# A change to a kernel

A Trainium2 kernel in raw Bass. Each change is traced through the code before it is run; then its result is given, and at the end why.

## The inputs

From the reference program:

~~~python
kernel_name = 'mk_xattn_seq_d2_seqx_r4_23e115'
~~~

The reference program's inputs, by name, type and shape:

~~~text
x: float32 [4, 512, 512]
ctx_1024: float32 [4, 1024, 256]
pos_1xS: int32 [1, 512]
mask_BxS_ik0: int32 [4, 512]
L0_xattn_W_mem: float32 [512, 256]
L0_xattn_W_gate: float32 [512, 1024]
L0_xattn_b_gate: float32 [512]
L0_xattn_norm_w: float32 [512]
L1_xattn_ln_in_w: float32 [512]
L1_xattn_ln_post_attn_w: float32 [512]
L1_xattn_ln_post_cross_w: float32 [512]
L1_xattn_v_qkv: float32 [512, 1536]
L1_xattn_l_qkv: float32 [512, 1536]
L1_xattn_v_dense: float32 [512, 512]
L1_xattn_l_dense: float32 [512, 512]
L1_xattn_cq_w: float32 [512, 256]
L1_xattn_ckv_w: float32 [256, 512]
L1_xattn_cdense_w: float32 [256, 512]
L1_xattn_v_gate: float32 [512, 1376]
L1_xattn_v_up: float32 [512, 1376]
L1_xattn_v_down: float32 [1376, 512]
L1_xattn_l_gate: float32 [512, 1376]
L1_xattn_l_up: float32 [512, 1376]
L1_xattn_l_down: float32 [1376, 512]
~~~

## The kernel

This version passes the check below. Parts that the changes do not touch are left out, as marked.

~~~python
from contextlib import ExitStack
import concourse.bass as bass
from concourse import mybir
F32 = mybir.dt.float32
F32R = mybir.dt.float32r
BF16 = mybir.dt.bfloat16
I32 = mybir.dt.int32
ALU = mybir.AluOpType
ACT = mybir.ActivationFunctionType
AX = mybir.AxisListType
P = 128
BANK = 512
EPS = 1e-6
class Lane:
    def __init__(self, engine, sem):
        self.engine, self.sem, self.count, self.passed = engine, sem, 0, {}
    def wait(self, *after):
        for sem, value in marks(after):
# ... lines 19 to 21 left out
    def do(self, emit, *after):
        self.wait(*after)
        self.count += 1
        emit(self.engine).then_inc(self.sem, 1)
        return (self.sem, self.count)
    def dma(self, port, out, in_, *after):
        self.wait(*after)
        port.count += 16
        self.engine.dma_start(out, in_).then_inc(port.sem, 16)
        return (port.sem, port.count)
# ... lines 32 to 42 left out
class Slot:
    def __init__(self, view, port=None):
        self.view, self.port, self.freed = view, port, []
class Ring:
    def __init__(self, slots):
        self.slots, self.next = slots, 0
    def take(self):
        slot = self.slots[self.next % len(self.slots)]
        self.next += 1
        return slot
    def skip_to_multiple(self, n):
        self.next = -(-self.next // n) * n
def f32(ap):
    return ap.bitcast(F32)
# ... lines 57 to 61 left out
def gemm(out, passes):
    def emit(e):
        for i, (lhsT, rhs) in enumerate(passes):
            last = e.matmul(out, lhsT, rhs, start=(i == 0), stop=(i == len(passes) - 1))
        return last
    return emit
def xattn_block(nc, dims, ins, const, out):
    B, T, D, E, M, NH, I = (dims[k] for k in ("B", "T", "D", "E", "M", "NH", "I"))
    HD, CC = D // NH, E
    CHD = CC // NH
    DT, TT, ET, MT = D // P, T // P, E // P, M // P
    assert T == BANK and D == BANK and M == 2 * BANK and HD == 32 and CHD == 16
    GH = P // HD
    L0_SCALE, SELF_SCALE, CROSS_SCALE = D ** -0.5, HD ** -0.5, CHD ** -0.5
    top = ExitStack()
    def sem(name):
        return top.enter_context(nc.semaphore(name))
    pe = Lane(nc.tensor, sem("pe_done"))
    act = Lane(nc.scalar, sem("act_done"))
    dve = Lane(nc.vector, sem("dve_done"))
    pool = Lane(nc.gpsimd, sem("pool_done"))
    sp = Lane(nc.sync, sem("sp_done"))
    all_ports = []
    def on_pool(emit, *after):
        return pool.do(emit, *after, (pool.sem, pool.count) if pool.count else None)
    def port(name):
        all_ports.append(Port(sem(name)))
        return all_ports[-1]
    def alloc(ctx, name, shape, dt=F32):
        return ctx.enter_context(nc.sbuf_tensor(name, shape, dt))
    def ring(ctx, name, n, shape, dt=F32, dma=False):
        return Ring([Slot(alloc(ctx, f"{name}{i}", shape, dt), port(f"{name}{i}_dma") if dma else None)
                     for i in range(n)])
    def pair(ctx, name, shape):
        return alloc(ctx, name + "_hi", shape, F32R), alloc(ctx, name + "_lo", shape, F32R)
# ... lines 97 to 104 left out
    def split(src, hi, lo, *after, copier=None):
        if copier is None:
            m_hi = act.do(lambda e: e.activation(hi, src, ACT.Copy), *after)
        else:
            m_hi = copier(hi, src, *after)
        m_lo = dve.do(lambda e: e.tensor_tensor(lo, src, f32(hi), ALU.subtract), *after, m_hi)
        return [m_hi, m_lo]
    hT = alloc(top, "hT", [P, B, DT, T])
# ... lines 113 to 121 left out
    VEXP, LEXP = 0, 1
    c_port = port("const_dma")
    for dst, src in ((ident[:, :], const["ident"]), (mean_w[:, :], const["mean_w"]),
# ... lines 125 to 129 left out
        consts = sp.dma(c_port, dst, src)
    eps_set = dve.do(lambda e: e.memset(eps_col[:, :], EPS))
    self_qk = nc.dram_tensor("self_qk", [B, 2, DT, 2, P, T], F32, kind="Internal").ap()
    self_v = nc.dram_tensor("self_v", [B, TT, P, D], F32, kind="Internal").ap()
    cross_k = nc.dram_tensor("cross_k", [B, ET, 2, P, M], F32, kind="Internal").ap()
    cross_v = nc.dram_tensor("cross_v", [B, MT, P, CC], F32, kind="Internal").ap()
    cross_q = nc.dram_tensor("cross_q", [B, ET, 2, P, T], F32, kind="Internal").ap()
    def norm_buffers(ctx, name, n=1, squares=2):
        return {"sq": ring(ctx, name + "_sq", squares, [P, T]), "rstd": ring(ctx, name + "_rstd", n, [P, T])}
    def square_sum(src, buf, *after):
        total = buf["rstd"].take()
        for t in range(DT):
            dst = buf["sq"].take() if t else total
            m = act.do(lambda e: e.activation(dst.view[:, :], src[:, t, :], ACT.Square), *after, dst.freed)
            if t == 0:
                added = m
            else:
                added = dve.do(lambda e: e.tensor_tensor(total.view[:, :], total.view[:, :], dst.view[:, :],
                                                         ALU.add), m, added)
                dst.freed = [added]
        return total, added
    def norm_rstd(total, ready, banks):
        bank = banks.take()
        m = pe.do(gemm(bank.view, [(mean_w[:, :], total.view[:, :])]), ready, bank.freed, consts)
        m = act.do(lambda e: e.activation(total.view[:, :], bank.view, ACT.Sqrt, bias=eps_col[:, 0:1]), m, eps_set)
        bank.freed = [m]
        return total, dve.do(lambda e: e.reciprocal(total.view[:, :], total.view[:, :]), m)
    def scaled(dst, src, norm, t, r, *after):
# ... lines 158 to 163 stand in the diff
            s = staging.take()
            rows, src = source(i)
            m = sp.dma(s.port, s.view[0:rows, 0:width], src, s.freed)
            raw = s.view[0:rows, 0:width]
            ms = split(raw, w[0][0:rows, i, 0:width], w[1][0:rows, i, 0:width], m)
            s.freed = ms
            out.append(ms)
        return out
    def pick(dst, mask, kl, ml, kv, mv, *after):
        m = act.do(lambda e: e.activation(dst, kl.view, ACT.Copy), ml, *after)
        kl.freed = [m]
        m = dve.do(lambda e: e.copy_predicated(dst, mask.bitcast(mybir.dt.uint16), kv.view), m, mv)
        kv.freed = [m]
        return m
    def bank_ring(first, n, width=1):
        return Ring([Slot(psum[:, first + i * width:first + (i + 1) * width, :] if width > 1 else psum[:, first + i, :])
# ... lines 180 to 182 left out
    every = slice(None)
    until_b = top.enter_context(ExitStack())
    cos = alloc(until_b, "cos", [P, T])
    sin = alloc(until_b, "sin", [P, T])
    turn_r = alloc(until_b, "turn_r", [P, P], F32R)
    is_v_row = alloc(until_b, "is_v_row", [P, B * TT, 1], BF16)
    with ExitStack() as ph:
        wm = pair(ph, "wm", [P, DT, E])
        wmT = pair(ph, "wmT", [P, ET, D])
        wgT = pair(ph, "wgT", [P, DT, D])
        wc = pair(ph, "wc", [P, ET, D])
        ckv = pair(ph, "ckv", [P, ET, 2 * CC])
        banks = bank_ring(0, 8)
        def load_x(b):
            h_ready[b] = sp.dma(port(f"x{b}_dma"), hT[:, b, :, :], ins["xT"][b].rearrange("(t p) n -> p t n", p=P))
        load_x(0)
        with ExitStack() as setup:
# ... lines 200 to 225 left out
            m1 = dve.do(lambda e: e.memset(picked[:, VEXP, :, T - 1:T], 0.0))
            m2 = dve.do(lambda e: e.tensor_tensor(picked[:, VEXP, :, 0:T - 1], types_f[:, :, 0:T - 1],
# ... lines 228 to 233 left out
            cols = ins["mask_cols"].rearrange("p (b t) -> p b t", b=B)
# ... lines 235 to 238 left out
            m1 = dve.do(lambda e: e.tensor_scalar(f1[:, :, :], this[:, :, :], 1.0, None, ALU.is_equal), ma)
            m2 = dve.do(lambda e: e.tensor_scalar(f2[:, :, :], following[:, :, :], 1.0, None, ALU.is_equal), mb, mc)
# ... lines 241 to 272 left out
        probs = ring(ph, "probs", 1, [P, M])
# ... lines 274 to 280 left out
        ready = {}
# ... lines 282 to 284 left out
        def take_memT(b):
            ready["memT"] = []
            for f in range(ET):
                for half in range(2):
                    s = mem_in.take()
                    cols = slice(half * T, (half + 1) * T)
# ... lines 291 to 293 left out
        def take_mem(b):
            ready["mem"] = []
            for quarter in range(4):
                s = mem_in.take()
                tiles = slice(quarter * MT // 4, (quarter + 1) * MT // 4)
                src = ins["ctx"][b].rearrange("(t p) e -> p t e", p=P)[:, tiles, :]
# ... lines 300 to 310 left out
        def cross_keys(b, i, half):
            cols = slice(half * BANK, (half + 1) * BANK)
# ... lines 313 to 327 left out
        def scores(qt):
            banks.skip_to_multiple(2)
            at = banks.next % 8
# ... lines 331 to 336 left out
            st, p = stat.take(), probs.take()
# ... lines 338 to 348 left out
        def turn_probs(qt, p, ready_p):
            out = []
            for half in range(2):
                k = banks.take()
                def emit(e):
                    for j in range(4):
                        at = (4 * half + j) * P
                        last = e.transpose(k.view[:, j * P:(j + 1) * P], p.view[:, at:at + P], ident[:, :])
                    return last
                turned = pe.do(emit, ready_p, k.freed)
                dst = slice(4 * half, 4 * half + 4), slice(qt * P, (qt + 1) * P)
# ... lines 360 to 369 left out
        for b in range(B):
# ... lines 371 to 393 left out
            for i in range(ET):
                k = banks.take()
                m = pe.do(gemm(k.view, products([(T_(mem, every, t, slice(i * P, i * P + P)),
                                                  T_(probsT, every, t, every)) for t in range(MT)])),
                          ready["mem"], free["probsT_in"], k.freed)
                k.freed = split(k.view, qT[0][:, i, :], qT[1][:, i, :], m, scored)
                a_ready += [k.freed]
            free["probsT"] = free["mem"] = [m]
            for f in range(DT):
                fcols = slice(f * P, (f + 1) * P)
                kz, kc = banks.take(), banks.take()
# ... lines 405 to 409 left out
                m = dve.do(lambda e: e.tensor_tensor(g.view[:, :], kz.view, zx[:, f, :], ALU.add),
                           mz, ready["zx"], g.freed)
# ... lines 412 to 417 left out
                h_ready[b] = dve.do(lambda e: e.tensor_tensor(hT[:, b, f, :], hT[:, b, f, :], g.view[:, :],
                                                              ALU.add), m, h_ready[b])
                g.freed = [h_ready[b]]
            free["qT"] = [mc]
            def finish_norm(b, total, m):
                r, m = norm_rstd(total, m, banks)
                for f in range(DT):
                    h_ready[b] = scaled(hT[:, b, f, :], hT[:, b, f, :], 0, f, r, m)
                r.freed = [h_ready[b]]
            rms = (b, *square_sum(hT[:, b, :, :], nb, h_ready[b]))
        finish_norm(*rms)
        barrier()
    with ExitStack() as ph:
        W3 = 3 * D
        wv = pair(ph, "wv_qkv", [P, DT, W3])
        wl = pair(ph, "wl_qkv", [P, DT, W3])
# ... lines 434 to 440 stand in the diff
        prod = ring(ph, "prod", 1, [P, T])
        qk_out = Ring([Slot(pair(ph, f"qk{i}", [P, T]), port(f"qk{i}_dma")) for i in range(2)])
        v_out = ring(ph, "sv_out", 1, [P, D], dma=True)
        w_ready = {}
        def load_part(part):
            cols = slice(part * D, (part + 1) * D)
            for x, w, name in ((LEXP, wl, "l_qkv"), (VEXP, wv, "v_qkv")):
                w_ready[x, part] = []
                for t in range(DT):
                    s = staging.take()
                    m = sp.dma(s.port, s.view[:, :], ins[name][t * P:(t + 1) * P, cols], s.freed)
                    s.freed = split(s.view[:, :], w[0][:, t, cols], w[1][:, t, cols], m)
                    w_ready[x, part] += [s.freed]
# ... lines 454 to 466 stand in the diff
            for expert, w in ((LEXP, wl), (VEXP, wv)):
                k = banks.take()
                pairs = [(T_(w, every, t, wcols), T_(x.view, every, t, xcols)) for t in range(DT)]
                m = pe.do(gemm(k.view, products([(c, a) for a, c in pairs] if rows else pairs)),
                          x.ready, w_ready[expert, part], k.freed)
                out.append((k, m))
            return out
        def rotate(b, part, f, s, hl, ms):
            kr = banks.take()
            mr = pe.do(gemm(kr.view, [(turn_r[:, :], hl.view[1][:, :]), (turn_r[:, :], hl.view[0][:, :])]),
                       ms, kr.freed)
            hl.freed = [mr]
            p = prod.take()
            m1 = dve.do(lambda e: e.tensor_tensor(s.view[:, :], s.view[:, :], cos[:, :], ALU.mult), ms)
            m2 = dve.do(lambda e: e.tensor_tensor(p.view[:, :], kr.view, sin[:, :], ALU.mult), mr, p.freed)
            kr.freed = [m2]
            m = on_pool(lambda e: e.tensor_tensor(s.view[:, :], s.view[:, :], p.view[:, :], ALU.add), m1, m2)
            p.freed = [m]
            o = qk_out.take()
            s.freed = split(s.view[:, :], o.view[0][:, :], o.view[1][:, :], m, o.freed)
            sp.dma(o.port, self_qk[b, part, f, 0, :, :], f32(o.view[0][:, :]), s.freed)
            o.freed = [sp.dma(o.port, self_qk[b, part, f, 1, :, :], f32(o.view[1][:, :]))]
# ... lines 489 to 491 left out
        for b in range(B):
            for i in range(2 * DT):
                part, f = divmod(i, DT)
                (kl, ml), (kv, mv) = expert_banks(x, slice(part * D + f * P, part * D + (f + 1) * P), every, part,
# ... lines 496 to 498 left out
                s = raw.take()
                m = pick(s.view[:, :], picked[:, VEXP, b, :], kl, ml, kv, mv, s.freed)
                hl = raw_hl.take()
                turning = (b, part, f, s, hl, split(s.view[:, :], hl.view[0][:, :], hl.view[1][:, :], m, hl.freed))
                if b == 0 and i in (1, 4):
                    load_part(1 + i // 4)
                if b + 1 < B and i == 4:
                    following_x = normed(b + 1)
            for t in range(TT):
                (kl, ml), (kv, mv) = expert_banks(x, slice(2 * D, W3), slice(t * P, (t + 1) * P), 2, True)
                if t == 0:
                    rotate(*turning)
                    turning = None
                s = v_out.take()
                mask = is_v_row[:, b * TT + t, :].to_broadcast([P, D])
                m = pick(s.view[:, :], mask, kl, ml, kv, mv, s.freed)
                s.freed = [sp.dma(s.port, self_v[b, t, :, :], s.view[:, :], m)]
            x.freed = [mv]
            x = following_x
# ... lines 518 to 526 stand in the diff
            st = stage[g]
            h, c = divmod(unit, chunks)
            s = score_sets.take()
            m = pe.do(set_views["row"](s, st, h, row_blocks[c]), st["loaded"], s.freed)
            s.freed = [dve.do(lambda e: e.tensor_reduce(
                st["max"].view[:, h * TT + col:h * TT + col + 1], view, AX.X, ALU.max), m, st["max"].freed)
                for col, view in set_views["maxima"](s, row_blocks[c])]
            st["maxed"] += s.freed
        def maxima_to_rows(g):
            st = stage[g]
            k = misc.take()
            n = G * TT
            m = pe.do(lambda e: e.transpose(k.view[0:n, 0:P], st["max"].view[:, 0:n], ident[:, :]),
                      st["maxed"], k.freed)
            st["max"].freed = [m]
            neg = bufs["neg"].take()
            m1 = dve.do(lambda e: e.tensor_scalar(neg.view[0][0:n, :], k.view[0:n, 0:P], -1.0, None, ALU.mult),
                        m, neg.freed)
            m2 = dve.do(lambda e: e.scalar_tensor_tensor(out=neg.view[1][0:n, :], in0=k.view[0:n, 0:P], scalar=-1.0,
                                                         in1=f32(neg.view[0][0:n, :]), op0=ALU.mult,
                                                         op1=ALU.subtract), m1)
            k.freed = [m1, m2]
            for part in range(2):
                row = f32(st["q"].view[neg_rows + part:neg_rows + part + 1, :, :]).rearrange(
                    "o h (t n) -> o (h t) n", n=P)
                st["neg_in"] = sp.dma(neg.port, row, f32(neg.view[part][0:n, :]), m1, m2)
            neg.freed = [st["neg_in"]]
        def exps(g, unit):
            st = stage[g]
            h, c = divmod(unit, chunks)
# ... lines 557 to 567 stand in the diff
            first = h % heads_per_out == 0 and c == 0
            last = h % heads_per_out == heads_per_out - 1 and c == chunks - 1
            if first:
                st["acc"] = accs.take()
# ... lines 572 to 597 stand in the diff
                yield
            m = dve.do(lambda e: e.tensor_tensor(ctx.view[:, :], ctx.view[:, :], sums.view[:, :], ALU.mult), ms)
            sums.freed = [m]
            yield from finish(n, ctx, m)
        def start(g):
# ... lines 603 to 610 stand in the diff
            turning, due = due, []
            while rows_done < min(groups * units, rows_by(n)):
                rows_of(*divmod(rows_done, units))
                rows_done += 1
                if rows_done % units == 0:
                    (due if rows_done > n + units else turning).append(rows_done // units - 1)
# ... lines 617 to 622 stand in the diff
                done, at, *operands = waiting.pop(0)
                m = values(done, at, *operands)
                if at == units - 1:
                    stage[done]["v_done"](m)
                for tasks in (side, closing):
                    for task in tasks[:1]:
                        if next(task, "over") == "over":
                            tasks.remove(task)
        drain(closing)
        drain(side)
    def drain(tasks):
        while tasks:
            for _ in tasks.pop(0):
                pass
    def stack(ctx, name, width, n_rows):
        return alloc(ctx, name, [n_rows, 4, width], F32R)
    with ExitStack() as ph:
        NEG = 3 * HD
        wdv, wdl = pair(ph, "wdv", [P, DT, D]), pair(ph, "wdl", [P, DT, D])
        q_ring = Ring([Slot(stack(ph, f"sq{i}", T, P)) for i in range(3)])
        k_ring = Ring([Slot(stack(ph, f"sk{i}", T, P)) for i in range(3)])
        for r_, n_ in ((q_ring, "sq"), (k_ring, "sk")):
            for i, s in enumerate(r_.slots):
                s.ports = [port(f"{n_}{i}_{j}_dma") for j in range(3)]
        VW = 2 * HD
        VEND = TT * NH * VW
        v_ring = ring(ph, "sv", 2, [P, VEND + VW])
        v_rows = ring(ph, "sv_rows", 1, [P, D], dma=True)
        bufs = {"max": ring(ph, "smax", 3, [P, 4 * TT]),
                "neg": Ring([Slot(pair(ph, f"sneg{i}", [4 * TT, P]), port(f"sneg{i}_dma")) for i in range(2)]),
                "probs": ring(ph, "sprobs", 3, [P, 1280]),
                "sums": ring(ph, "ssums", 2, [P, T]), "ctx": ring(ph, "sctx", 2, [P, T])}
        xs = pair(ph, "cx", [P, DT, T])
        xe = ring(ph, "cxe", 2, [P, T], dma=True)
        for s in k_ring.slots:
# ... lines 658 to 660 left out
        for vs in v_ring.slots:
# ... lines 662 to 667 left out
        state = {}
        def load_group(g):
            b, f = divmod(g, DT)
            q, k = q_ring.take(), k_ring.take()
            ms = []
            for s, part, order in ((q, 0, (0, 1, 0)), (k, 1, (0, 0, 1))):
                for j, hl in enumerate(order):
                    src = self_qk[b, part, f, hl, :, :].rearrange("(h r) t -> r h t", h=GH)
                    ms.append(sp.dma(s.ports[j], f32(s.view[j * HD:(j + 1) * HD, :, :]), src, s.freed))
            def v_lhs(h, t):
                head = f * GH + h
                at = (t * NH + head) * VW
                return vs.view[:, at:at + P]
            def v_done(m):
                if f == DT - 1:
                    vs.freed = [m]
            vs, v_ready = values_of(b, f)
            return {"q": q, "k": k, "loaded": ms, "v_lhs": v_lhs, "v_ready": v_ready, "v_done": v_done}
        def values_of(b, f):
            if f == 0:
                vs = v_ring.take()
                vms = []
                for t in range(TT):
                    r_ = v_rows.take()
                    m = sp.dma(r_.port, r_.view[:, :], self_v[b, t, :, :], r_.freed)
                    dst = vs.view[:, t * NH * VW:(t + 1) * NH * VW].rearrange("p (h w) -> p h w", w=VW)[:, :, 0:HD]
                    src = r_.view[:, :].rearrange("p (h w) -> p h w", w=HD)
                    vms.append(on_pool(lambda e, dst=dst, src=src: e.tensor_copy(dst, src), m, vs.freed))
                    r_.freed = vms[-1:]
                state["v"] = vs, vms
            return state["v"]
        def flat(s):
            return s.view.rearrange("p a n -> p (a n)")
        def row_scores(s, st, h, blocks):
            def emit(e):
                for i in blocks:
                    n = P * (i + 1)
                    at = at_of[n]
# ... lines 706 to 708 left out
                    last = e.matmul(o[:, at + n - P:at + n], ident16[:, :], causal[:, 0, :], start=False, stop=True,
                                    skip_group_check=True)
                return last
            return emit
        def col_scores(s, st, h, blocks):
            def emit(e):
                for j in blocks:
                    n = T - P * j
                    at = at_of[n]
# ... lines 718 to 720 left out
                    last = e.matmul(o[:, at:at + P], ident16[:, :], causal[:, 1, :], start=False, stop=True,
                                    skip_group_check=True)
# ... lines 723 to 728 left out
        def pv_blocks(blocks):
            return [(j, slice(j * P, T), slice(at_of[T - j * P], at_of[T - j * P] + T - j * P)) for j in blocks]
        xs_free, xs_ready, side = [], {}, []
        def finish(n, ctx, m):
            b, f = divmod(n, DT)
            yield
            if f == 0:
                drain(side)
            ctx.freed = split(ctx.view[:, :], xs[0][:, f, :], xs[1][:, f, :], m, xs_free)
            xs_ready.setdefault(b, []).append(ctx.freed)
            if f == DT - 1:
                side.append(dense(b))
        def dense(b):
            for f in range(DT):
                yield
                both = []
                for w, w_ready in ((wdl, wdl_ready), (wdv, wdv_ready)):
                    k = outs.take()
                    pairs = [(T_(w, every, t, slice(f * P, (f + 1) * P)), T_(xs, every, t, every)) for t in range(DT)]
                    both.append((k, pe.do(gemm(k.view, products(pairs)), xs_ready[b], w_ready, k.freed)))
# ... lines 749 to 751 left out
                h_ready[b] = dve.do(lambda e: e.tensor_tensor(hT[:, b, f, :], hT[:, b, f, :], s.view[:, :], ALU.add),
                                    m, h_ready[b])
                s.freed = [h_ready[b]]
            xs_free[:] = [mv]
        attention(B * DT, GH, sets, outs, outs, bufs, load_group, [range(TT)], [range(TT)],
                  SELF_SCALE, views, NEG, pv_blocks, 1, finish, side, lag=2, group_slots=3,
                  rows_by=lambda n: n + GH + 3)
        barrier()
    with ExitStack() as ph:
        wcq = pair(ph, "wcq", [P, DT, CC])
        staging = ring(ph, "cq_stage", 4, [P, CC], dma=True)
        nb = norm_buffers(ph, "n2", n=B)
        tmp = ring(ph, "cn_tmp", 2, [P, T])
        cns = Ring([Slot(pair(ph, f"cn{i}", [P, DT, T])) for i in range(2)])
        q_out = Ring([Slot(pair(ph, f"cq{i}", [P, T]), port(f"cq{i}_dma")) for i in range(2)])
# ... lines 767 to 781 stand in the diff
                                                  T_(cn.view, every, t, every)) for t in range(DT)])),
                          ms, wcq_ready, k.freed)
                s = q_out.take()
                k.freed = split(k.view, s.view[0][:, :], s.view[1][:, :], m, s.freed)
                sp.dma(s.port, cross_q[b, i, 0, :, :], f32(s.view[0][:, :]), k.freed)
                s.freed = [sp.dma(s.port, cross_q[b, i, 1, :, :], f32(s.view[1][:, :]))]
            cn.freed = [m]
        barrier()
    with ExitStack() as ph:
        NEG = 4 * CHD + 32
        wcd = pair(ph, "wcd", [P, ET, D])
        q_ring = Ring([Slot(stack(ph, f"xq{i}", T, P)) for i in range(2)])
        k_ring = Ring([Slot(stack(ph, f"xk{i}", M, P)) for i in range(2)])
# ... lines 795 to 820 stand in the diff
        GPT = P // (4 * CHD)
        state = {}
        def load_group(g):
            b, i = divmod(g, NH // 4)
            f, part0 = i // GPT, (i % GPT) * 4 * CHD
            q, k = q_ring.take(), k_ring.take()
            ms = []
            for s, dram, order in ((q, cross_q, (0, 1, 0, 1)), (k, cross_k, (0, 0, 1, 1))):
# ... lines 829 to 857 stand in the diff
                for half in range(2):
                    last = e.matmul(s.view[:, half, :], st["q"].view[0:NEG, h, i * P:(i + 1) * P],
                                    st["k"].view[0:NEG, h, half * BANK:(half + 1) * BANK], start=True, stop=True)
                return last
            return emit
        def col_scores(s, st, h, blocks):
            def emit(e):
                for n, j in enumerate(blocks):
                    last = e.matmul(s.view[:, n, :], st["k"].view[0:NEG + 2, h, j * P:(j + 1) * P],
                                    st["q"].view[0:NEG + 2, h, :], start=True, stop=True)
                return last
            return emit
        views = {"row": row_scores, "col": col_scores,
                 "maxima": lambda s, blocks: [(blocks[0], s.view.rearrange("p a n -> p (a n)"))],
                 "used": lambda s: s.view.rearrange("p a n -> p (a n)")}
        def pv_blocks(blocks):
            return [(j, slice(0, T), slice(n * BANK, (n + 1) * BANK)) for n, j in enumerate(blocks)]
        side, cs_free, cs_ready = [], [], {}
        def finish(n, ctx, m):
            b, f = divmod(n, ET)
            yield
            if f == 0:
                drain(side)
            ctx.freed = split(ctx.view[:, :], cs[0][:, f, :], cs[1][:, f, :], m, cs_free)
            cs_ready.setdefault(b, []).append(ctx.freed)
            if f == ET - 1:
                side.append(dense(b))
        def dense(b):
            for f in range(DT):
                yield
                k = outs.take()
                m = pe.do(gemm(k.view, products([(T_(wcd, every, t, slice(f * P, f * P + P)), T_(cs, every, t, every))
                                                 for t in range(ET)])), cs_ready[b], wcd_ready, k.freed)
                h_ready[b] = dve.do(lambda e: e.tensor_tensor(hT[:, b, f, :], hT[:, b, f, :], k.view, ALU.add),
                                    m, h_ready[b])
                k.freed = [h_ready[b]]
            cs_free[:] = [m]
        def rows_by(n):
            g, unit = divmod(n, 4 * TT)
# ... lines 897 to 903 stand in the diff
        xn = pair(ph, "mn", [P, B * DT, T])
        tmp = ring(ph, "mtmp", 2, [P, T])
        nb = norm_buffers(ph, "n3", 1)
        up_w = Ring([Slot(pair(ph, f"up_w{i}", [P, 4 * DT, P])) for i in range(2)])
        down_w = Ring([Slot(pair(ph, f"down_w{i}", [P, 2, D])) for i in range(2)])
        up_stage = ring(ph, "up_stage", 2, [P, DT, P], dma=True)
        down_stage = ring(ph, "down_stage", 1, [P, D], dma=True)
        act_buf = ring(ph, "silu", 2, [P, T])
        hid = Ring([Slot([pair(ph, f"hid{i}_{x}", [P, T]) for x in "vl"]) for i in range(2)])
# ... lines 913 to 928 stand in the diff
            ums, dms = [], []
            for j, name in enumerate(("v_gate", "v_up", "l_gate", "l_up")):
                s = up_stage.take()
                m = sp.dma(s.port, s.view[:, :, 0:n],
                           ins[name].rearrange("(t p) i -> p t i", p=P)[:, :, i * P:i * P + n], s.freed)
                s.freed = split(s.view[:, :, 0:n], u.view[0][:, j * DT:(j + 1) * DT, 0:n],
                                u.view[1][:, j * DT:(j + 1) * DT, 0:n], m, u.freed)
                ums += [s.freed]
            for x, name in enumerate(("v_down", "l_down")):
                s = down_stage.take()
                m = sp.dma(s.port, s.view[0:n, :], ins[name][i * P:i * P + n, :], s.freed)
                s.freed = split(s.view[0:n, :], d.view[0][0:n, x, :], d.view[1][0:n, x, :], m, d.freed)
                dms += [s.freed]
            return n, u, d, ums, dms
        def hidden(b, tile):
            n, u, d, ums, dms = tile
            hd = hid.take()
            ready = []
            for x in (VEXP, LEXP):
                kg, ku = gu_banks.take(), gu_banks.take()
                done = []
                for j, k in ((2 * x, kg), (2 * x + 1, ku)):
                    done.append(pe.do(gemm(k.view[0:n, :], products(
                        [(T_(u.view, every, j * DT + t, slice(0, n)), T_(xn, every, b * DT + t, every))
                         for t in range(DT)])), xn_ready[b], ums, k.freed))
# ... lines 954 to 962 left out
                a.freed = split(a.view[0:n, :], hd.view[x][0][0:n, :], hd.view[x][1][0:n, :], m, hd.freed)
                ready += [a.freed]
            u.freed = done
            return hd, ready
        def down(b, tile, hd, ready):
            n, u, d, ums, dms = tile
            for f in range(DT):
                k = o_banks.take()
                m = pe.do(gemm(k.view, products(
                    [((d.view[0][0:n, x, f * P:(f + 1) * P], d.view[1][0:n, x, f * P:(f + 1) * P]),
                      (hd.view[x][0][0:n, :], hd.view[x][1][0:n, :])) for x in (VEXP, LEXP)])),
                    ready, dms, k.freed)
                h_ready[b] = dve.do(lambda e, f=f, k=k, b=b: e.tensor_tensor(hT[:, b, f, :], hT[:, b, f, :], k.view,
                                                                             ALU.add), m, h_ready[b])
                k.freed = [h_ready[b]]
            hd.freed = [m]
            d.freed = [m]
        def write_out(b):
# ... lines 981 to 990 stand in the diff
                        write_out(pend[0])
                pend = now
                if b == 1 and i + 1 < IT:
                    following = load_tile(i + 1)
            tile = following
        down(*pend)
        write_out(B - 1)
        sp.wait(stores)
    top.close()
_NAMES = {"ctx": "ctx_1024", "pos": "pos_1xS", "mask": "mask_BxS_ik0"}
_NAMES.update({n: "L0_xattn_" + n for n in ("W_mem", "W_gate", "b_gate", "norm_w")})
# ... lines 1002 to 1005 left out
def constants(T, D, NH):
    import numpy as np
    HD = D // NH
# ... lines 1009 to 1016 left out
    at = np.arange(P)
    low = np.where(at[None, :] > at[:, None], -1e38, 0.0)
    return {
        "ident": np.eye(P, dtype=np.float32), "mean_w": np.full((P, P), 1.0 / D, np.float32),
        "causal": np.stack([low, low.T], axis=1).astype(np.float32),
        "rope": rope, "turn": turn,
        "row_no": (np.arange(T // P)[None, :] * P + at[:, None]).astype(np.float32),
    }
def kernel(**inputs):
# ... lines 1026 to 1038 left out
    B, D, T = arrays["xT"].shape
    M, E = arrays["ctx"].shape[1:]
    dims = dict(B=B, T=T, D=D, E=E, M=M, NH=16, I=arrays["v_gate"].shape[1])
    for views, of, suffix in ((ins, dict(arrays), "_dram"), (const, constants(T, D, dims["NH"]), "_const")):
        for name, a in of.items():
            arrays.pop(name, None)
            arrays[name + suffix] = a
            views[name] = nc.dram_tensor(name + suffix, a.shape, mybir.dt.from_np(a.dtype),
# ... lines 1047 to 1051 left out
~~~

## The check

Each version is built for the chip and then run in the instruction-level simulator with its race detector on. The run must end, and the outputs must be finite and agree with the reference within bounds. A version can fail by a data race, a semaphore race, a deadlock, NaN or inf, wrong values, a read of memory that it has not written, or a refusal by the build. The simulator fills memory that was never written with NaN and refuses most reads of bytes that still belong to an earlier tile.

## Change 1, to the kernel above

~~~diff
--- before.py
+++ after.py
@@ -158,6 +158,21 @@
         return dve.do(lambda e: e.scalar_tensor_tensor(out=dst, in0=src, scalar=norm_ws[:, norm, t:t + 1],
                                                        in1=r.view[:, :], op0=ALU.mult, op1=ALU.mult),
                       *after, consts)
+    def normalised(jobs, tmp, r, rm):
+        out, pending = [], []
+        def low(s, lo, hi, m, m_hi):
+            s.freed = [dve.do(lambda e: e.tensor_tensor(lo, s.view[:, :], f32(hi), ALU.subtract), m, m_hi)]
+            out.append([m_hi, s.freed])
+        for src, norm, t, hi, lo, after in jobs:
+            s = tmp.take()
+            m = scaled(s.view[:, :], src, norm, t, r, rm, s.freed)
+            m_hi = act.do(lambda e: e.activation(hi, s.view[:, :], ACT.Copy), m, after)
+            pending.append((s, lo, hi, [m, after], m_hi))
+            r.freed = [m]
+            if len(pending) > 1:
+                low(*pending.pop(0))
+        low(*pending.pop(0))
+        return out
     def load_split(w, n, source, staging, width):
         out = []
         for i in range(n):
@@ -434,7 +449,7 @@
         staging = ring(ph, "qkv_stage", 2, [P, D], dma=True)
         banks = bank_ring(0, 8)
         xs = Ring([Slot(pair(ph, f"xn{i}", [P, DT, T])) for i in range(2)])
-        tmp = ring(ph, "xn_tmp", 1, [P, T])
+        tmp = ring(ph, "xn_tmp", 2, [P, T])
         nb = norm_buffers(ph, "n1", squares=1)
         raw = ring(ph, "raw", 2, [P, T])
         raw_hl = Ring([Slot(pair(ph, "raw_hl", [P, T]))])
@@ -454,13 +469,8 @@
         def normed(b):
             r, rm = norm_rstd(*square_sum(hT[:, b, :, :], nb, h_ready[b]), banks)
             x = xs.take()
-            x.ready = []
-            for t in range(DT):
-                s = tmp.take()
-                m = scaled(s.view[:, :], hT[:, b, t, :], 1, t, r, rm, s.freed)
-                s.freed = split(s.view[:, :], x.view[0][:, t, :], x.view[1][:, t, :], m, x.freed)
-                x.ready += [s.freed]
-            r.freed = [m]
+            x.ready = normalised([(hT[:, b, t, :], 1, t, x.view[0][:, t, :], x.view[1][:, t, :], x.freed)
+                                  for t in range(DT)], tmp, r, rm)
             return x
         def expert_banks(x, wcols, xcols, part, rows):
             out = []
@@ -518,9 +528,11 @@
         barrier()
     until_b.close()
     def attention(groups, G, score_sets, accs, misc, bufs, load_group, row_blocks, col_blocks, scale,
-                  set_views, neg_rows, pv_blocks, heads_per_out, finish, side, lag, group_slots, rows_by):
+                  set_views, neg_rows, pv_blocks, heads_per_out, finish, side, lag, group_slots, rows_by,
+                  split_probs=None):
         stage = {}
         closing = []
+        unsplit = []
         chunks = len(col_blocks)
         units = G * chunks
         def rows_of(g, unit):
@@ -557,11 +569,26 @@
             s = score_sets.take()
             m = pe.do(set_views["col"](s, st, h, col_blocks[c]), st["neg_in"], s.freed)
             p = bufs["probs"].take()
+            ready = []
+            if split_probs:
+                hl = bufs["probs_hl"].take()
+                ready = [act.do(lambda e: e.activation(hl.view[0][:, :], set_views["used"](s), ACT.Exp, scale=scale),
+                                m, hl.freed)]
             s.freed = [act.do(lambda e: e.activation(p.view[:, :], set_views["used"](s), ACT.Exp, scale=scale),
                               m, p.freed)]
             if unit == units - 1:
                 st["q"].freed = st["k"].freed = [m]
+            if split_probs:
+                unsplit.append((p, hl, ready, s.freed))
+                return hl, ready
             return p, s.freed
+        def low_probs(p, hl, ready, exped):
+            parts = []
+            for cols, put in ((slice(0, split_probs), dve.do), (slice(split_probs, None), on_pool)):
+                parts.append(put(lambda e: e.tensor_tensor(hl.view[1][:, cols], p.view[:, cols],
+                                                           f32(hl.view[0][:, cols]), ALU.subtract), ready, exped))
+            p.freed = parts
+            ready.extend(parts)
         def values(g, unit, p, ready):
             st = stage[g]
             h, c = divmod(unit, chunks)
@@ -572,26 +599,39 @@
             acc = st["acc"]
             parts = list(pv_blocks(col_blocks[c]))
             def emit(e):
+                whole = p.view[::-1] if split_probs else [p.view]
                 for n, (block, cols, pcols) in enumerate(parts):
-                    x = e.matmul(acc.view[:, cols], st["v_lhs"](h, block), p.view[:, pcols],
-                                 start=first and n == 0, stop=last and n == len(parts) - 1, skip_group_check=True)
+                    for part, probs in enumerate(whole):
+                        x = e.matmul(acc.view[:, cols], st["v_lhs"](h, block), probs[:, pcols],
+                                     start=first and n == part == 0,
+                                     stop=last and n == len(parts) - 1 and part == len(whole) - 1,
+                                     skip_group_check=True)
                 return x
             m = pe.do(emit, ready, st["v_ready"], acc.freed if first else None)
             p.freed = [m]
             if last:
+                at = 64 if split_probs else 32
                 n = (g * G + h) // heads_per_out
                 rows = slice(32 * (n % 4), 32 * (n % 4) + 32)
                 if n % 4 == 0:
-                    stage["o"] = bufs["ctx"].take(), bufs["sums"].take(), []
-                ctx, sums, ms = stage["o"]
+                    low = bufs["low"].take() if split_probs else None
+                    stage["o"] = bufs["ctx"].take(), bufs["sums"].take(), low, []
+                ctx, sums, low, ms = stage["o"]
                 m1 = act.do(lambda e: e.activation(ctx.view[rows, :], acc.view[0:32, :], ACT.Copy), m, ctx.freed)
-                m2 = dve.do(lambda e: e.tensor_copy(sums.view[rows, :], acc.view[32:64, :]), m, sums.freed)
+                m2 = dve.do(lambda e: e.tensor_copy(sums.view[rows, :], acc.view[at:at + 32, :]), m, sums.freed)
                 acc.freed = [m1, m2]
-                ms += [m1, m2]
+                if low:
+                    acc.freed += [act.do(lambda e: e.activation(low.view[rows, :], acc.view[32:64, :], ACT.Copy),
+                                         m, low.freed)]
+                ms += acc.freed
                 if n % 4 == 3:
-                    closing.append(close(n // 4, ctx, sums, ms))
+                    closing.append(close(n // 4, ctx, sums, low, ms))
             return m
-        def close(n, ctx, sums, ms):
+        def close(n, ctx, sums, low, ms):
+            yield
+            if low:
+                ms = [dve.do(lambda e: e.tensor_tensor(ctx.view[:, :], ctx.view[:, :], low.view[:, :], ALU.add), ms)]
+                low.freed = ms
             for half in range(2):
                 cols = slice(half * T // 2, (half + 1) * T // 2)
                 ms = [dve.do(lambda e: e.reciprocal(sums.view[:, cols], sums.view[:, cols]), ms)]
@@ -603,8 +643,11 @@
             stage[g] = load_group(g)
             stage[g]["max"] = bufs["max"].take()
             stage[g]["maxed"] = []
+            if "spread" in stage[g]:
+                closing.append(stage[g]["spread"])
         for g in range(min(groups, group_slots)):
             start(g)
+        drain(closing)
         rows_done, due, waiting = 0, [], []
         for n in range(groups * units):
             g, unit = divmod(n, units)
@@ -617,6 +660,8 @@
             for ready_group in turning:
                 maxima_to_rows(ready_group)
             waiting.append((g, unit, *exps(g, unit)))
+            while len(unsplit) > (n < groups * units - 1):
+                low_probs(*unsplit.pop(0))
             if unit == units - 1 and g + group_slots < groups:
                 start(g + group_slots)
             while len(waiting) > lag or (waiting and n == groups * units - 1):
@@ -767,15 +812,11 @@
         banks = bank_ring(0, 8)
         wcq_ready = load_split(wcq, DT, lambda i: (P, ins["cq_w"][i * P:(i + 1) * P, :]), staging, CC)
         sums = [square_sum(hT[:, b, :, :], nb, h_ready[b]) for b in range(B)]
+        rstds = [norm_rstd(*sums[b], banks) for b in range(B)]
         for b in range(B):
-            r, rm = norm_rstd(*sums[b], banks)
             cn = cns.take()
-            ms = []
-            for t in range(DT):
-                s = tmp.take()
-                m = scaled(s.view[:, :], hT[:, b, t, :], 2, t, r, rm, s.freed)
-                s.freed = split(s.view[:, :], cn.view[0][:, t, :], cn.view[1][:, t, :], m, cn.freed)
-                ms += [s.freed]
+            ms = normalised([(hT[:, b, t, :], 2, t, cn.view[0][:, t, :], cn.view[1][:, t, :], cn.freed)
+                             for t in range(DT)], tmp, *rstds[b])
             for i in range(ET):
                 k = banks.take()
                 m = pe.do(gemm(k.view, products([(T_(wcq, every, t, slice(i * P, i * P + P)),
@@ -795,26 +836,28 @@
         for r_, n_ in ((q_ring, "xq"), (k_ring, "xk")):
             for i, s in enumerate(r_.slots):
                 s.ports = [port(f"{n_}{i}_{j}_dma") for j in range(4)]
-        VW = 4 * CHD
-        VEND = MT * NH * VW
-        v_ring = ring(ph, "xv", 2, [P, VEND + VW])
-        v_rows = ring(ph, "xv_rows", 2, [P, CC], dma=True)
+        VW = 6 * CHD
+        VEND = MT * 4 * VW
+        v_ring = Ring([Slot(alloc(ph, f"xv{i}", [P, VEND + 2 * CHD], F32R)) for i in range(3)])
+        v_rows = ring(ph, "xv_rows", 1, [P, MT, 4 * CHD], dma=True)
         bufs = {"max": ring(ph, "xmax", 2, [P, 4 * TT]),
                 "neg": Ring([Slot(pair(ph, f"xneg{i}", [4 * TT, P]), port(f"xneg{i}_dma")) for i in range(2)]),
-                "probs": ring(ph, "xprobs", 5, [P, 1024]),
-                "sums": ring(ph, "xsums", 1, [P, T]), "ctx": ring(ph, "xctx", 2, [P, T])}
+                "probs": ring(ph, "xprobs", 2, [P, 1024]),
+                "probs_hl": Ring([Slot(pair(ph, f"xprobs_hl{i}", [P, 1024])) for i in range(3)]),
+                "sums": ring(ph, "xsums", 1, [P, T]), "low": ring(ph, "xlow", 1, [P, T]),
+                "ctx": ring(ph, "xctx", 2, [P, T])}
         cs = pair(ph, "cctx", [P, ET, T])
         staging = ring(ph, "cd_stage", 2, [P, D], dma=True)
-        for s in k_ring.slots:
-            z = on_pool(lambda e, s=s: e.memset(f32(s.view[64:96, :, :]), 0.0))
-            s.freed = [z, on_pool(lambda e, s=s: e.memset(f32(s.view[96:P, :, :]), 1.0))]
-        for s in q_ring.slots:
-            s.freed = [on_pool(lambda e, s=s: e.memset(f32(s.view[64:P, :, :]), 0.0))]
-        for vs in v_ring.slots:
-            z = on_pool(lambda e: e.memset(vs.view[:, :], 0.0))
-            pairs = vs.view[:, 0:VEND].rearrange("p (h o w) -> p h o w", o=2, w=VW)
-            vs.freed = [on_pool(lambda e: e.memset(pairs[:, :, o, (2 + o) * CHD:(3 + o) * CHD], 1.0), z)
-                        for o in range(2)]
+        for k, q, put in ((k_ring.slots[0], q_ring.slots[0], dve.do), (k_ring.slots[1], q_ring.slots[1], on_pool)):
+            k.pads = [put(lambda e: e.memset(f32(k.view[64:96, :, :]), 0.0)),
+                      put(lambda e: e.memset(f32(k.view[96:P, :, :]), 1.0))]
+            q.pads = [put(lambda e: e.memset(f32(q.view[64:P, :, :]), 0.0))]
+        for n, vs in enumerate(v_ring.slots):
+            put = on_pool if n else dve.do
+            z = put(lambda e: e.memset(f32(vs.view[:, :]), 0.0))
+            vs.freed = [put(lambda e: e.memset(f32(vs.view[:, 0:VEND]).rearrange(
+                "p (n w) -> p n w", w=2 * VW)[:, :, o * VW + (4 + o) * CHD:o * VW + (5 + o) * CHD], 1.0), z)
+                for o in range(2)]
         wcd_ready = load_split(wcd, ET, lambda i: (P, ins["cdense_w"][i * P:(i + 1) * P, :]), staging, D)
         sets = bank_ring(0, 3, 2)
         accs, outs = bank_ring(6, 1), bank_ring(7, 1)
@@ -829,29 +872,28 @@
                 for j, hl in enumerate(order):
                     src = dram[b, f, hl, part0:part0 + 4 * CHD, :].rearrange("(h r) t -> r h t", h=4)
                     ms.append(sp.dma(s.ports[j], f32(s.view[j * CHD:(j + 1) * CHD, :, :]), src, s.freed))
+            vs, v_ready = v_ring.take(), []
+            r_ = v_rows.take()
+            m_in = sp.dma(r_.port, r_.view[:, :, :], cross_v[b, :, :, i * 4 * CHD:(i + 1) * 4 * CHD].rearrange(
+                "t p w -> p t w"), r_.freed)
+            def spread():
+                yield
+                yield
+                for a in range(4):
+                    at = a * VW + a % 2 * CHD
+                    hi, lo = (vs.view[:, 0:VEND].rearrange("p (t n) -> p t n", t=MT)[
+                        :, :, at + k * 2 * CHD:at + k * 2 * CHD + CHD] for k in range(2))
+                    raw = r_.view[:, :, a * CHD:(a + 1) * CHD]
+                    m = on_pool(lambda e: e.tensor_copy(hi, raw), m_in, vs.freed)
+                    v_ready.append(on_pool(lambda e: e.tensor_tensor(lo, raw, f32(hi), ALU.subtract), m))
+                r_.freed = v_ready[-1:]
             def v_lhs(h, t):
-                at = (t * NH + i * 4 + h) * VW
+                at = (t * 4 + h) * VW
                 return vs.view[:, at:at + P]
             def v_done(m):
-                if i == NH // 4 - 1:
-                    vs.freed = [m]
-            vs, v_ready = values_of(b, i)
-            return {"q": q, "k": k, "loaded": ms, "v_lhs": v_lhs, "v_ready": v_ready, "v_done": v_done}
-        def values_of(b, i):
-            if i == 0:
-                vs = v_ring.take()
-                vms = []
-                for t in range(MT):
-                    r_ = v_rows.take()
-                    m = sp.dma(r_.port, r_.view[:, :], cross_v[b, t, :, :], r_.freed)
-                    for o in range(2):
-                        dst = vs.view[:, t * NH * VW:(t + 1) * NH * VW].rearrange("p (h o w) -> p h o w", o=2, w=VW)[
-                            :, :, o, o * CHD:(o + 1) * CHD]
-                        src = r_.view[:, :].rearrange("p (h o w) -> p h o w", o=2, w=CHD)[:, :, o, :]
-                        vms.append(on_pool(lambda e, dst=dst, src=src: e.tensor_copy(dst, src), m, vs.freed))
-                    r_.freed = vms[-2:]
-                state["v"] = vs, vms
-            return state["v"]
+                vs.freed = [m]
+            return {"q": q, "k": k, "loaded": ms + q.pads + k.pads, "v_lhs": v_lhs, "v_ready": v_ready,
+                    "v_done": v_done, "spread": spread()}
         def row_scores(s, st, h, blocks):
             (i,) = blocks
             def emit(e):
@@ -897,7 +939,8 @@
             return 4 * TT * (g + 1) + min(4 * TT, -(-(unit + 1) * 4 * TT // (4 * TT - 2)))
         attention(B * NH // 4, 4, sets, accs, outs, bufs, load_group, [(i,) for i in range(TT)],
                   [(2 * j, 2 * j + 1) for j in range(MT // 2)], CROSS_SCALE, views,
-                  NEG, pv_blocks, 2, finish, side, lag=3, group_slots=2, rows_by=rows_by)
+                  NEG, pv_blocks, 2, finish, side, lag=3, group_slots=2, rows_by=rows_by,
+                  split_probs=384)
         barrier()
     with ExitStack() as ph:
         IT = -(-I // P)
@@ -913,16 +956,10 @@
         gu_banks = bank_ring(0, 4)
         o_banks = bank_ring(4, 4)
         xn_ready = []
-        for b in range(B):
+        def take_norm(b):
             r, rm = norm_rstd(*square_sum(hT[:, b, :, :], nb, h_ready[b]), gu_banks)
-            ms = []
-            for t in range(DT):
-                s = tmp.take()
-                m = scaled(s.view[:, :], hT[:, b, t, :], 3, t, r, rm, s.freed)
-                s.freed = split(s.view[:, :], xn[0][:, b * DT + t, :], xn[1][:, b * DT + t, :], m)
-                ms += [m, s.freed]
-            r.freed = [m]
-            xn_ready.append(ms)
+            xn_ready.append(normalised([(hT[:, b, t, :], 3, t, xn[0][:, b * DT + t, :], xn[1][:, b * DT + t, :], None)
+                                        for t in range(DT)], tmp, r, rm))
         def load_tile(i):
             n = min(P, I - i * P)
             u, d = up_w.take(), down_w.take()
@@ -981,10 +1018,14 @@
             stores.append(sp.dma(port(f"out{b}_dma"), out[b].rearrange("(t p) n -> p t n", p=P), hT[:, b, :, :],
                                  h_ready[b]))
         pend = None
+        take_norm(0)
         tile = load_tile(0)
+        take_norm(1)
         for i in range(IT):
             for b in range(B):
                 now = (b, tile, *hidden(b, tile))
+                if i == 0 and b + 2 < B:
+                    take_norm(b + 2)
                 if pend:
                     down(*pend)
                     if i == IT - 1 and b > 0:
~~~

### Trace

1. The hunks in order.
   - `normalised` is new: `tmp` slots, a deferred subtraction, `r.freed`.
   - qkv phase: `xn_tmp` goes from 1 to 2 slots, and `normed` uses the helper.
   - `attention` gains `split_probs`, `unsplit`, a `probs_hl` ring and `low_probs`.
   - `values` does two matmuls per block and copies an extra `low` part; `close` adds `low`.
   - `start` appends a `spread` generator to `closing`, and a `drain(closing)` follows the start loop.
   - The main loop runs `low_probs` one unit late.
   - Cross-query phase: all `rstds` are made first.
   - Cross attention: F32R `xv` with 3 slots, `xv_rows` with 1 slot, `xprobs` 2, `xprobs_hl` 3, pads split between VectorE and GpSimd, and `values_of` removed.
   - MLP: `take_norm` is interleaved with the tile loop.

2. `normalised`, four jobs over two `tmp` slots. Does job 2 overwrite slot 0 too early? Job 0 leaves one pending entry. Job 1 makes two, so `low` for job 0 runs and sets `s.freed`. That subtraction waits for `m_hi`, so its mark also covers the ScalarE read. Job 2 then takes slot 0 and waits for that mark. The last `low` empties the list. `lo` also waits for `after`, so the old readers of `x` are covered. `r.freed` holds the last `scaled`, and VectorE marks count up. Closed.

3. Norm statistics. The cross-query phase computes B `rstds` before use; `norm_buffers(ph, "n2", n=B)` gives one total per b. The MLP keeps one `rstd` slot: `take_norm(1)` takes it after `r.freed` was set by b=0. In `square_sum` the first write into `total` waits for `dst.freed`, and there `dst` is `total`. That closes it. For b≥2, `take_norm` comes before the first `down` of that pass, and `hidden` for b=2 follows it. `xn_ready[2]` exists by then.

4. Layout of cross V. CHD=16, VW=96, MT=8, VEND=8·4·96=3072, width 3104. The last `v_lhs` starts at 31·96=2976 and ends at 3104, inside the tensor. Even heads: hi 0-15, lo 32-47, ones 64-79. Odd heads: hi 16-31, lo 48-63, ones 80-95. The accumulator therefore has values in rows 0-31, low parts in 32-63 and sums in 64-95, matching `at = 64`. Rows 96-127 receive the neighbour's columns or the zeroed tail and are never read. Closed.

5. Space in the cross phase, in KiB: wcd 8, q 16, k 32, xv 36.4, rows 2, neg 2, probs 8, probs_hl 24, sums 2, low 2, ctx 4, cctx 8, staging 4, about 148. `hT` adds 8 per batch entry. Nothing near 208 for a small B. The qkv phase grows by 2 KiB only; its total cannot be formed because several allocations are left out.

6. `low_probs` on GpSimd touches `p` and `hl`, both SBUF, so the rule that GpSimd cannot reach PSUM is kept. `ready.extend(parts)` mutates the list already in `waiting`. Unit n's `low_probs` runs at n+1 and its `values` at n+3, so the waits are present. `p` has two slots: `exps(n)` reuses the one of n-2, whose `low_probs` ran in trip n-1. Closed.

7. `probs_hl` has three slots with `lag=3`. Is a slot reused before its matmul?
   - Trips n=0, 1, 2 call `exps` and take hl slots 0, 1, 2. `waiting` has length 1, 2, 3, and `while len(waiting) > lag` stays false, so no `values` has run.
   - Trip n=3: `exps(3, ...)` runs `hl = bufs["probs_hl"].take()`, which gives slot 3 % 3 = 0. Its `freed` is still `[]`, since only `values` sets it through `p.freed = [m]`.
   - The ScalarE Exp of unit 3 into `hl.view[0]` therefore waits only for its own score matmul `m`. Unit 0's hi part is overwritten.
   - After that, `waiting` has length 4 and `values(0)` is issued. Its TensorE read waits for unit 0's exps and subtractions, `v_ready` and `acc.freed`. None of them orders it against unit 3's Exp.
   - In a middle trip, n=10 takes slot 1, last used by unit 7. `values(7)` is issued after `exps(10)`, and `freed` carries the mark of `values(4)`. The overlap repeats on each trip.
   - Nothing orders ScalarE's write with TensorE's read. This is a data race on SBUF, and where the Exp comes first unit 0 is multiplied by unit 3's probabilities.

8. `xv_rows` has one slot and `spread` is lazy. Who reads the rows of group 0?
   - The loop `for g in range(min(groups, group_slots))` calls `start(0)` and `start(1)`, with `group_slots=2`.
   - `load_group(0)` issues the DMA into the only slot: port value 16, `r_.freed` `[]`. The body of `spread` does not run at the call; it is only appended to `closing`.
   - `load_group(1)` takes the same slot, and `r_.freed` is still `[]`, because the assignment `r_.freed = v_ready[-1:]` sits in the unrun generator. A second DMA writes the same bytes with no wait: port value 32.
   - Only then does `drain(closing)` emit group 0's `tensor_copy` on GpSimd, waiting for 16.
   - `Lane.dma` adds no wait of its own. The Trainium skill's page on DMA says two DMAs through the same engine are not ordered, and only the completion semaphore gives an order. So the two writes race, and the second also races with GpSimd's read of the raw rows.
   - The same page warns that two DMAs in flight on one semaphore can fill each other's count. The wait for 16 can be met by mixed increments, so a semaphore race stands beside the data race.

9. Later groups. `start(2)` comes at n=15, after the initial drain set `r_.freed`. Its spread needs three steps, and about sixteen `values` calls precede the next `start`, with a `close` costing about five. `v_ready` is complete before group 2's first `values`. The late trips are sound; the initial pair is not.

10. Weighing. Two unordered accesses exist on every schedule. The first met is in the cross-attention prologue: the second `xv_rows` DMA against the first one and against the GpSimd copy. The `probs_hl` reuse at unit 3 follows. The semaphore race shares the prologue fault but needs the later GpSimd wait to show, while the overlapping DMA writes come earlier. Wrong values would also follow, yet the detector should stop on the memory conflict first. The forecast is a data race.

Verdict before the run: it fails with a data race (chance of passing: 3 in 100).

### Result

The version failed with a data race.

~~~text
RaceCondition: Single-core race (core 0)
WRITE(sctx1) without proper synchronization with prior op WRITE(sctx1) which is DVE instruction #654, but this WRITE is only synchronized with DVE instructions through #653.
Prior Instruction I-6843 : DVE TensorTensor wait:S[dve_done]>=648 out=[dt.float32@sctx1_set:[[512, 128], [1, 512]]] in=[dt.float32@sctx1_set:[[512, 128], [1, 512]], dt.float32@ssums1_set:[[512, 128], [1, 512]]] op=AluOpType.mult  update:S[dve_done]++1
Current Instruction I-6896 : ACT Activation wait:S[pe_done]>=370 out=[dt.float32@sctx1_set:[[512, 32], [1, 512]]] in=[dt.float32@psum_set+3584:[[4096, 32], [1, 512]], 0, 1, 0] func=ActivationFunctionType.Copy  update:S[act_done]++1
~~~

## Trying a fix

The trace missed this one. ScalarE copies 32 rows into `sctx1`, knowing VectorE only through #653, while #654, `close`'s full-width product, wrote that slot. `ctx.freed` is set only after `finish`'s split. The first bare `yield` in `close` raises a closing from four steps to five. Self-attention adds one closing per four `values` calls and advances one step after each call. Slot 0 closes at calls 3 to 7, slot 1 at 8 to 12, but call 12 takes slot 1 before its fifth step. Without `low`, the extra yield must go; a larger ring would only postpone the growing lag. The same take-before-freed slip stands at steps 7 and 8: `probs_hl` needs lag plus one slots, and each first `spread` must run before the next `start`.

~~~diff
--- before.py
+++ after.py
@@ -629,6 +629,6 @@
             return m
         def close(n, ctx, sums, low, ms):
-            yield
             if low:
+                yield
                 ms = [dve.do(lambda e: e.tensor_tensor(ctx.view[:, :], ctx.view[:, :], low.view[:, :], ALU.add), ms)]
                 low.freed = ms
@@ -648,5 +648,5 @@
         for g in range(min(groups, group_slots)):
             start(g)
-        drain(closing)
+            drain(closing)
         rows_done, due, waiting = 0, [], []
         for n in range(groups * units):
@@ -844,5 +844,5 @@
                 "neg": Ring([Slot(pair(ph, f"xneg{i}", [4 * TT, P]), port(f"xneg{i}_dma")) for i in range(2)]),
                 "probs": ring(ph, "xprobs", 2, [P, 1024]),
-                "probs_hl": Ring([Slot(pair(ph, f"xprobs_hl{i}", [P, 1024])) for i in range(3)]),
+                "probs_hl": Ring([Slot(pair(ph, f"xprobs_hl{i}", [P, 1024])) for i in range(4)]),
                 "sums": ring(ph, "xsums", 1, [P, T]), "low": ring(ph, "xlow", 1, [P, T]),
                 "ctx": ring(ph, "xctx", 2, [P, T])}
~~~

A self-attention closing again takes four steps, so slot 1 is freed at call 11. Unit 4 reuses hi/lo slot 0 after `values(0)`, and the second row load waits for GpSimd's last read. The fourth pair adds 8 KiB, about 156 in that phase against roughly 164 before the change. Cross closings keep five steps, but the next `xsums` take is eight calls later. The remaining risk is a hidden fault in left-out lines or later phases. Chance of passing: 83 in 100.

The patched version passed the check.

The patch cures the reported race, and the pass, without a chip run, supports it. No run tested the `probs_hl` and `drain` hunks alone. Call 11 is false: slot 1 is freed at call 10. "each first `spread` must run" is too strong, since two `xv_rows` slots would also do. "the extra yield must go" is too strong as well, since advancing `closing` twice per `values` call would also free slot 1 before call 12. The patch gives up the overlap of group 1's row load with group 0's spread.

## Why change 1 failed

In this kernel's rings, a slot's next writer needs a mark that covers its last user, and that mark must be set before the ring comes round. The rule comes from code and message. Before the change a close took 4 `next` calls, as many as the units of a self-attention group, so two slots held. A chip would be harmed: the copy is queued before the old split, on ScalarE, which the Trainium skill's PSUM page calls strict FIFO, so the split reads overwritten rows.

The trace in hindsight. The outcome was reached by a wrong cause. Step 10 decided it, saying "The first met is in the cross-attention prologue"; the first reported race is in self-attention, an earlier phase. Step 9 counted "a `close` costing about five" but tested it only against cross-attention's sixteen units per group, not self-attention's four. Steps 7 and 8 hold by the code, though no run shows either alone. The patched version has neither fault: a fourth `probs_hl` slot, and a `drain(closing)` after each initial `start`.

To carry over. When a generator advanced once per unit gains a `yield`, count its steps against the units per group for each caller, and check that the slot's `freed` is set before the ring comes round.
